# A change to a kernel

A Trainium2 kernel in Tile. Each change is traced through the code before it is run; then its result is given, and at the end why.

## The inputs

From the reference program:

~~~python
kernel_name = 'mk_gnn_resnorm_d1_gnn_r8_718a2d'
~~~

The reference program's inputs, by name, type and shape:

~~~text
x: float32 [6250, 64]
src: int32 [206250]
dst: int32 [206250]
edge_attr_64: float32 [206250, 64]
L0_gnn_Wq: float32 [3, 64, 64]
L0_gnn_bq: float32 [3, 64]
L0_gnn_Wk: float32 [3, 64, 64]
L0_gnn_bk: float32 [3, 64]
L0_gnn_Wv: float32 [3, 64, 64]
L0_gnn_bv: float32 [3, 64]
L0_gnn_We: float32 [3, 64, 64]
L0_gnn_Ws: float32 [3, 64, 64]
L0_gnn_bs: float32 [3, 64]
L0_gnn_ln_gamma: float32 [2, 64]
L0_gnn_ln_beta: float32 [2, 64]
~~~

## The kernel

This version passes the check below. Parts that the changes do not touch are left out, as marked.

~~~python
from collections import deque
from contextlib import ExitStack
from functools import partial
import concourse.bass as bass
import concourse.tile as tile
from concourse import mybir
from concourse.bass import ds
from concourse.masks import make_identity
from concourse._compat import with_exitstack
F32 = mybir.dt.float32
I32 = mybir.dt.int32
BF16 = mybir.dt.bfloat16
# ... lines 13 to 18 left out
P = 128
D = 64
L = 3
T = 4
CH = T * P
BIG = 1.0e30
M_INIT = -1.0e20
NONE = 1.0e6
EPS = 1e-5
W = 32
BITS = 5
FAR = 2.0**100
GS = 4
LB = 4
TC = 6
CE = TC * P
HT = TC // 2
HE = HT * P
FB = 4
KB = 4
WB = 8
NW = 8
WT = 2
NP = NW // WT
QUOTA = P // 2 // WT
CELLS = 2 * NW - 1
HALF = NW // 2
# ... lines 46 to 53 stand in the diff
LATER = (1, 4, 8)
SPREAD = 9
@with_exitstack
def general_path(
    ctx: ExitStack,
    tc: tile.TileContext,
    x: bass.AP,
    src: bass.AP,
    dst: bass.AP,
    ea: bass.AP,
    Wq: bass.AP,
    bq: bass.AP,
    Wk: bass.AP,
    bk: bass.AP,
    Wv: bass.AP,
    bv: bass.AP,
    We: bass.AP,
    Ws: bass.AP,
    bs: bass.AP,
    gamma: bass.AP,
    beta: bass.AP,
    out: bass.AP,
):
    nc = tc.nc
    N = out.shape[0]
    NB = x.shape[0] // P
    NC = dst.shape[0]
    GS = 4
    groups = [(g, min(GS, NB - g)) for g in range(0, NB, GS)]
    J = -(-NC * NB // P)
    const = ctx.enter_context(tc.tile_pool(name="const", bufs=1))
    dram = ctx.enter_context(tc.tile_pool(name="dram", bufs=1, space=bass.MemoryType.DRAM))
    state = ctx.enter_context(tc.tile_pool(name="state", bufs=1))
    psum = ctx.enter_context(tc.tile_pool(name="psum", bufs=2, space=bass.MemoryType.PSUM))
    def ps(tag):
        return psum.tile([P, 512], F32, tag=tag, name=f"ps_{tag}")
# ... lines 90 to 93 left out
    for i, (w, b) in enumerate(((Wv, bv), (Wk, bk), (Ws, bs))):
        cols = slice(i * D, (i + 1) * D)
        nc.sync.dma_start(wcat[:, :, cols], w.rearrange("l i o -> i l o"))
        nc.scalar.dma_start(bcat[:, :, cols], b.partition_broadcast(P))
# ... lines 98 to 114 left out
    nc.scalar.dma_start(gb[:, :, 0, :], gamma.partition_broadcast(P))
    nc.scalar.dma_start(gb[:, :, 1, :], beta.partition_broadcast(P))
# ... lines 117 to 128 left out
    with tc.tile_pool(name="plan", bufs=1) as plan:
        NK = -(-NC // P)
        rows = plan.tile([P, NK, CH], I32, name="rows")
        first = plan.tile([P, NK], F32, name="first")
        last = plan.tile([P, NK], F32, name="last")
        nc.vector.memset(first, NONE)
        nc.vector.memset(last, -1.0)
        for k in range(NK):
            n = min(P, NC - k * P)
            nc.sync.dma_start(rows[:n, k, :], dst[k * P : k * P + n, :])
            nc.vector.tensor_reduce(first[:n, k : k + 1], rows[:n, k, :], AX.X, ALU.min)
            nc.vector.tensor_reduce(last[:n, k : k + 1], rows[:n, k, :], AX.X, ALU.max)
        nc.vector.tensor_scalar(first, first, -float(P), None, ALU.add)
        base = plan.tile([P, NB], F32, name="base")
        nc.gpsimd.iota(base, pattern=[[P, NB]], base=0, channel_multiplier=0, allow_small_or_imprecise_dtypes=True)
        chunk = plan.tile([P, NK], F32, name="chunk")
        nc.gpsimd.iota(chunk, pattern=[[P, NK]], base=0, channel_multiplier=1, allow_small_or_imprecise_dtypes=True)
        c_lo = plan.tile([P, NK], F32, name="c_lo")
        nc.vector.tensor_scalar(c_lo, chunk, -NONE, None, ALU.add)
        c_hi = plan.tile([P, NK], F32, name="c_hi")
        nc.vector.tensor_scalar(c_hi, chunk, 1.0, None, ALU.add)
        p_lo, p_hi = ps("a"), ps("s")
        for k in range(NK):
            has = plan.tile([P, NB], F32, tag="has", bufs=2, name="has")
            nc.vector.tensor_scalar(has, base, first[:, k : k + 1], None, ALU.is_gt)
            nc.vector.scalar_tensor_tensor(has, base, last[:, k : k + 1], has, ALU.is_le, ALU.mult)
            for col, p in ((c_lo, p_lo), (c_hi, p_hi)):
                m = plan.tile([P, NB], F32, tag="m", bufs=4, name="m")
                nc.vector.tensor_scalar(m, has, col[:, k : k + 1], None, ALU.mult)
                nc.tensor.transpose(p[:NB, k * P : (k + 1) * P], m, ident)
        span = plan.tile([NB, 3], F32, name="span")
# ... lines 160 to 164 left out
        ones = plan.tile([NB, P], F32, name="ones")
        nc.vector.memset(ones, 1.0)
        spread = plan.tile([NB, 2, P], F32, name="spread")
        nc.vector.tensor_scalar(spread[:, 0, :], ones, span[:, 0:1], None, ALU.mult)
        nc.vector.tensor_scalar(spread[:, 1, :], ones, span[:, 2:3], None, ALU.mult)
        upto = plan.tile([NB, NB], F32, name="upto")
        nc.gpsimd.memset(upto, 1.0)
        nc.gpsimd.affine_select(
            out=upto, in_=upto, compare_op=ALU.is_ge, fill=0.0, base=0, pattern=[[1, NB]], channel_multiplier=-1
# ... lines 174 to 177 left out
        end = plan.tile([P, NB], F32, name="end")
        nc.vector.tensor_copy(end, p_end[:, :NB])
        shift = plan.tile([P, NB], F32, name="shift")
        nc.vector.tensor_copy(shift, p_first[:, :NB])
        step = plan.tile([P, NB], F32, name="step")
# ... lines 183 to 185 left out
        pair = plan.tile([P, J], F32, name="pair")
        nc.gpsimd.iota(pair, pattern=[[1, J]], base=0, channel_multiplier=J, allow_small_or_imprecise_dtypes=True)
        of_b = plan.tile([P, J], F32, name="of_b")
        nc.vector.memset(of_b, 0.0)
        of_c = plan.tile([P, J], F32, name="of_c")
        nc.vector.tensor_scalar(of_c, pair, shift[:, 0:1], None, ALU.add)
        for b in range(NB - 1):
            past = plan.tile([P, J], F32, tag="past", bufs=2, name="past")
            nc.vector.tensor_scalar(past, pair, end[:, b : b + 1], None, ALU.is_ge)
            nc.vector.tensor_tensor(of_b, of_b, past, ALU.add)
            nc.vector.scalar_tensor_tensor(of_c, past, step[:, b : b + 1], of_c, ALU.mult, ALU.add)
        both = plan.tile([P, J, 2], I32, name="both")
# ... lines 198 to 204 left out
    total = nc.values_load(
# ... lines 206 to 208 left out
        skip_runtime_bounds_check_because="a sum of NB counts of at most NC each",
# ... lines 210 to 225 left out
    for layer in range(L):
        table = dram.tile([NB * P, 2 * D], F32, name=f"table{layer}")
        with tc.tile_pool(name=f"node{layer}", bufs=2) as work:
            for g, n in groups:
# ... lines 230 to 260 left out
        with tc.tile_pool(name=f"ahead{layer}", bufs=1) as ahead, tc.tile_pool(name=f"edge{layer}", bufs=2) as work:
            def load(pipe, iv):
                c = nc.values_load(
# ... lines 264 to 267 left out
                    skip_runtime_bounds_check_because="pairs of a block run from its first chunk to its last",
                )
                feat = pipe.intermediate_tile([P, T, 3 * D], F32, name="feat")
# ... lines 271 to 273 left out
                for t in range(T):
                    nc.gpsimd.indirect_dma_start(
                        out=feat[:, t, : 2 * D],
                        out_offset=None,
                        in_=table[:, :],
                        in_offset=bass.IndirectOffsetOnAxis(ap=idx[:, t : t + 1], axis=0),
                    )
                nc.sync.dma_start(to, dst[ds(c, 1), :].to_broadcast([P, CH]))
                nc.sync.dma_start(feat[:, :, 2 * D :], ea[ds(c, 1)].rearrange("o (t p) d -> p (o t) d", p=P))
                return feat, to, idx
            def attend(pipe, iv, loaded):
                feat, to, _ = loaded
# ... lines 286 to 297 left out
                for t in range(T):
                    nc.tensor.transpose(pt[:, t * P : (t + 1) * P], feat[:, t, D:], ident)
# ... lines 300 to 329 left out
                for t in range(T):
                    vals = feat[:, t, :].rearrange("p (a d) -> p a d", d=D)[:, 0:3:2, :]
# ... lines 332 to 340 left out
        with tc.tile_pool(name=f"post{layer}", bufs=2) as work:
# ... lines 342 to 344 left out
            for g, n in groups:
# ... lines 346 to 371 left out
    with tc.tile_pool(name="end", bufs=1) as work:
# ... lines 373 to 410 left out
):
    nc = tc.nc
    N = out.shape[0]
    NB = x.shape[0] // P
    tiles = dst.shape[0] * T
    NT = (tiles - 1) // (LB * TC)
    REST = tiles - NT * LB * TC
    assert NT > LEAD[0] and REST <= TC
    NC = NT * LB + 1
    NK = -(-NC // P)
# ... lines 421 to 424 left out
    groups = [(g, min(GS, end - g)) for g in range(0, end, GS)] + [(end, NB - end)]
    done = []
    for g, n in groups:
# ... lines 428 to 431 left out
    units = [(k * LB, LB) for k in range(NT)] + [(NT * LB, 1)]
    batches = units
    def size(k):
        return TC if k < NT else REST
    const = ctx.enter_context(tc.tile_pool(name="const", bufs=1))
    dram = ctx.enter_context(tc.tile_pool(name="dram", bufs=1, space=bass.MemoryType.DRAM))
    state = ctx.enter_context(tc.tile_pool(name="state", bufs=1))
    inputs = ctx.enter_context(tc.tile_pool(name="inputs", bufs=1))
    feats = ctx.enter_context(tc.tile_pool(name="feats", bufs=FB))
    tos = ctx.enter_context(tc.tile_pool(name="tos", bufs=2))
    turns = ctx.enter_context(tc.tile_pool(name="turns", bufs=1))
    ahead = ctx.enter_context(tc.tile_pool(name="ahead", bufs=3))
    work = ctx.enter_context(tc.tile_pool(name="work", bufs=2))
    small = ctx.enter_context(tc.tile_pool(name="small", bufs=3))
    gates = ctx.enter_context(tc.tile_pool(name="gates", bufs=4 * LB))
    nodes = ctx.enter_context(tc.tile_pool(name="nodes", bufs=2))
    early = ctx.enter_context(ExitStack())
    sorts = early.enter_context(tc.tile_pool(name="sorts", bufs=2))
    psum = [early.enter_context(tc.tile_pool(name="psum0", bufs=1, space=bass.MemoryType.PSUM))]
    stock = [early.enter_context(tc.tile_pool(name="picks0", bufs=2))]
    bank_of = {"node": "g", "s0": "s", "s1": "s", "w0": "p", "w1": "p"}
    def ps(use):
        tag = bank_of.get(use, use)
        wide = 2 if len(psum) > 1 and tag == "x" else 1
        return psum[-1].tile(
            [P, wide * 512], F32, tag=tag, name=f"ps_{tag}", bufs={"a": 2, "x": len(psum)}.get(tag, 1)
        )
    U0 = LEAD[0]
    STEP = -(-(N - WB * P) // (NW - 1))
    assert WB * P < 2 * STEP and (NW - 1) * STEP + WB * P <= NB * P
    parts = [inputs.tile([P, 2, HALF * WB, D], F32R, name="parts")]
# ... lines 463 to 473 stand in the diff
    maskS = dram.tile([NT, P, CE], BF16, name="maskS")
    keyS = dram.tile([NT, NP, LB, P], FP16, name="keyS")
    skS = [dram.tile([P, NB, D + 1], F32, name=f"skS{i}") for i in range(L)]
    xts = [x] + [dram.tile([NB * P, D], F32, name=f"x{i}") for i in range(1, L)]
    HEAD = U0 * LB * TC
    src_a = const.tile([P, HEAD], I32, name="src_a")
    nc.sync.dma_start(src_a, src[:, :HEAD])
    src_b = const.tile([P, tiles], I32, name="src_b")
    loaded = {}
    filled = {}
    def fetch(layer, k):
        c0, m = batches[k]
        feat = feats.tile([P, LB * TC * 2 * D], F32, name="feat")
        if layer or placed(layer, k):
            half = feat[:, LB * TC * D :]
            if layer and placed(layer, k):
                nc.sync.dma_start(half, eaP[k])
            else:
                filled[k] = half
            feat = feat.rearrange("p (h c t d) -> p c t h d", h=2, c=LB, d=D)
        else:
            feat = feat.rearrange("p (c t h d) -> p c t h d", h=2, c=LB, d=D)
        if not placed(layer, k):
            n = m * size(k)
            e0 = k * LB * CE
            nc.sync.dma_start(
                feat.rearrange("p c t h d -> p (c t) h d")[:, :n, 1]
                if layer == 0
                else half[:, : n * D].rearrange("p (t d) -> p t d", d=D),
                ea[e0 : e0 + n * P].rearrange("(t p) d -> p t d", p=P),
            )
# ... lines 505 to 523 stand in the diff
            return src_a, i
        return src_b, i
    def gather_all(layer, k):
        for c in range(batches[k][1]):
            gather(layer, k, c, *indices(layer, k, c))
    pending = []
    def await_turn(layer, k):
        pending.extend((layer, k, c) for c in range(batches[k][1]))
    def release(layer, upto, copy=nc.vector.tensor_copy):
        while pending and pending[0][0] == layer and pending[0][1] * LB + pending[0][2] < upto:
            layer, k, c = pending.pop(0)
            index, i = indices(layer, k, c)
            n = size(k)
            gate = gates.tile([P, TC], I32, name="gate")
            copy(gate[:, :n], index[:, i : i + n])
            gather(layer, k, c, gate, 0)
    ident = const.tile([P, P], F32, name="ident")
    make_identity(nc, ident)
    count = const.tile([P, 1], F32, name="count")
    nc.gpsimd.iota(count, pattern=[[0, 1]], base=0, channel_multiplier=1, allow_small_or_imprecise_dtypes=True)
    spot = const.tile([P, HT], F32, name="spot")
    nc.gpsimd.iota(
        spot, pattern=[[P, HT]], base=NW * QUOTA, channel_multiplier=1, allow_small_or_imprecise_dtypes=True
# ... lines 547 to 551 left out
    rows = [start[:, k * CE : (k + 1) * CE].bitcast(I32) for k in range(NK)]
    nc.vector.memset(rows[NK - 1], N)
    for k in range(NK):
        n = min(P, NC - k * P)
        whole = min(n, NT * LB - k * P)
        e0 = k * P * CE
        nc.sync.dma_start(rows[k][:whole, :], dst[e0 : e0 + whole * CE].rearrange("(c e) -> c e", e=CE))
        if whole < n:
            e0 += whole * CE
            nc.sync.dma_start(
                rows[k][whole:n, : REST * P], dst[e0 : e0 + REST * P].rearrange("(c e) -> c e", e=REST * P)
            )
        if not k:
            nc.scalar.dma_start(src_b, src)
# ... lines 566 to 578 left out
    nc.scalar.dma_start(sb[:, :, :D], bs.partition_broadcast(P))
# ... lines 580 to 583 left out
    entered = {g: rows_of(g, n) for g, n in groups[:2]}
# ... lines 585 to 592 left out
    assert 5 * NC <= 4 * GS * R and NC <= GS * P
# ... lines 594 to 599 left out
    def locate(k, m):
        half = HE // 4 if k else HE // 2
        for i in range(CE // half):
            at = slice(k * CE + i * half, k * CE + (i + 1) * half)
            if k:
                room = sorts.tile([P, HE], F32, name="turned", bufs=3)
            else:
                room = sorts.tile([P, CE], F32, name="eT")
            place = room[:, :half]
            bits = room[:, half : half + (BITS + 1) * half // 2].bitcast(BF16)
# ... lines 610 to 628 left out
    code = nodes.tile([P, GS * P], F32, name="qs", bufs=1)[:, : 2 * P]
# ... lines 630 to 632 left out
        for at in (j * (BITS + 1), P + j * W):
# ... lines 634 to 645 left out
    for k in range(NK):
        n = min(P, NC - k * P)
        nc.vector.tensor_reduce(span[:n, k, 0:1], rows[k][:n, :], AX.X, ALU.min)
        nc.vector.tensor_reduce(span[:n, k, 1:2], rows[k][:n, :], AX.X, ALU.max)
# ... lines 650 to 656 left out
    def mask_out(k):
        n = min(P, NC - k * P)
        nc.vector.tensor_scalar(
            start[:n, k * CE : (k + 1) * CE], rows[k][:n], float(N), span[:n, k, 0:1], ALU.min, ALU.subtract
        )
    eq = const.tile([D, L, P], F32, name="eq")
    be = const.tile([P, L], F32, name="be")
    def widen(i):
# ... lines 665 to 667 left out
        room = nodes.tile([P, GS * P], F32, name="qs", bufs=1)
        e, wqT = room[:D, :P], room[:D, P : P + D]
# ... lines 670 to 686 left out
    def judge():
        for _ in range(3):
            yield
        first, last = ends[:, :, 0], ends[:, :, 1]
# ... lines 691 to 695 left out
        for (g, n), c in zip(groups, done):
# ... lines 697 to 699 left out
        nc.vector.tensor_tensor(odd[:, 0, :], limit, first, ALU.is_gt)
        yield
        nc.vector.memset(limit, float((GS - 1) * P))
        for k in range(2, len(groups) + 1):
            nodes_ready = (groups[k][0] - 1) * P if k < len(groups) else NB * P
            nc.vector.memset(limit[:, LB * k :], float(nodes_ready))
            yield
        nc.vector.tensor_tensor(odd[:, 1, :], first, limit, ALU.is_gt)
        nc.vector.tensor_tensor(odd[:, 0, :], odd[:, 0, :], odd[:, 1, :], ALU.max)
        yield
        nc.vector.scalar_tensor_tensor(odd[:, 1, :], last, -float(W), first, ALU.add, ALU.is_ge)
        nc.vector.tensor_tensor(odd[:, 0, :], odd[:, 0, :], odd[:, 1, :], ALU.max)
        yield
        nc.vector.scalar_tensor_tensor(
            odd[:, 1, : NC - 2], first[:, : NC - 2], float(W), first[:, 2:], ALU.add, ALU.is_gt
# ... lines 715 to 722 left out
    NG = -(-NT * LB // GC)
    few = const.tile([1, NW, NG], F32, name="few")
# ... lines 725 to 731 left out
    odd = const.tile([P, GC * TC], BF16, name="odd")
    kbs = const.tile([P, NT, NP, LB], mybir.dt.uint8, name="kbs")
    four = const.tile([P, KB], F32, name="four")
    shift = const.tile([P, TC, 2], F32, name="shift")
    stamps = [const.tile([P, LB * TC, W], BF16, name=f"stamp{i}") for i in range(2)]
    def tools():
# ... lines 738 to 742 left out
        for j in range(2):
            nc.vector.tensor_scalar(
                second, count, float(P // WT), float(STEP), ALU.is_lt if j else ALU.is_ge, ALU.mult
            )
            nc.vector.tensor_scalar(shift[:, :NP, j], ruler[:, :NP], float(WT * STEP), second, ALU.mult, ALU.add)
        nc.vector.memset(odd, 0.0)
        nc.vector.memset(odd.rearrange("p (c j s) -> p c j s", j=2, s=TC)[:, :, 1], 1.0)
        nc.vector.memset(bound[:, 0:1], -1.0)
        nc.vector.memset(bound[:, CELLS:], FAR)
        nc.vector.tensor_scalar(bound[:, 1:CELLS:2], ruler[:, 1:NW], float(STEP), None, ALU.mult)
        nc.vector.tensor_scalar(
            bound[:, 2:CELLS:2], ruler[:, : NW - 1], float(STEP), float(WB * P), ALU.mult, ALU.add
        )
        nc.vector.memset(left[:, 0], 0.0)
        at = [ident[:, i::W] for i in range(ROW_K + 1)]
# ... lines 758 to 769 left out
    def mark(g):
        c0 = g * GC
        m = min(GC, NT * LB - c0)
        n = m * TC
        H = 2 * m
        k, r0 = c0 // P, c0 % P
        S = src_b[:, c0 * TC : c0 * TC + n]
        misc = sorts.tile([P, ROWS, GC * TC], BF16, name="misc", bufs=3)[:, :, :n]
        pos = sorts.tile([P, GC * TC], F32, name="pos", bufs=3)[:, :n]
        room = sorts.tile([P, NW + 2, GC * TC], F32, name="spare", bufs=1)
        spare = room[:, :, :n]
        wide = room[:, :NW].rearrange("p r c -> p (r c)")
        past = wide.bitcast(BF16).rearrange("p (q i h) -> p q i h", q=2 * NW, i=HT)[:, :, :, :H]
        ranks = wide.bitcast(FP16).rearrange("p (i q h) -> p i q h", q=2 * NW, i=HT)[:, :, :, :H]
        kinds = sorts.tile([P, CELLS, HT, 2 * GC], BF16, name="kinds", bufs=1)[:, :, :, :H]
        flags = sorts.tile([P, 4, GC * TC], BF16, name="flags", bufs=1)
        adds = flags.rearrange("p r (i h) -> p r i h", i=HT)[:, :, :, :H]
        used = -(-CELLS * 2 * GC // (GC * TC))
        sofar = room[0:1, used:NW].rearrange("o r c -> o (r c)")[:, : NW * H]
        sofar = sofar.rearrange("o (w h) -> o w h", w=NW)
        by = "p (h i) -> p h i"
        across = "p (h i) -> p i h"
        r, u, v = spare[:, NW], spare[:, NW + 1], spare[:, 0]
# ... lines 793 to 801 left out
        nc.vector.tensor_tensor(adds, past[:, 1:NW:2], past[:, NW + 1 :: 2], ALU.add)
# ... lines 803 to 809 left out
        tally = room[0:1, :used].rearrange("o r c -> o (r c)")[:, : CELLS * H]
# ... lines 811 to 815 left out
        for w in range(NW):
# ... lines 817 to 820 left out
            if w < NW - 1:
# ... lines 822 to 825 left out
        nc.vector.tensor_scalar(over[:, 1:CELLS:2], sofar[:, : NW - 1], 0.0, None, ALU.min)
        yield
        nc.vector.tensor_reduce(few[:, : NW - 1, g], over[:, 2:CELLS:2], AX.X, ALU.min)
        nc.vector.tensor_reduce(few[:, NW - 1 :, g], sofar[:, NW - 1 :], AX.X, ALU.min)
# ... lines 830 to 838 left out
        nc.vector.tensor_tensor(
            ranks[:, :, : NW - 1], ranks[:, :, : NW - 1], ranks[:, :, NW:CELLS], ALU.add
        )
        yield
        nc.vector.tensor_tensor(ranks[:, :, :4], ranks[:, :, :4], ranks[:, :, 4:NW], ALU.add)
# ... lines 844 to 858 left out
        wide = spare[:, 1]
# ... lines 860 to 865 left out
        which, turned = spare[:, 2].bitcast(I32), spare[:, 3]
# ... lines 867 to 875 left out
        whole = [spare[:, 2 + i].bitcast(I32) for i in range(2)]
# ... lines 877 to 879 left out
        nc.vector.scalar_tensor_tensor(v, u, -float(STEP), S, ALU.mult, ALU.add)
        yield
        nc.vector.scalar_tensor_tensor(whole[1], back, float(STEP), v, ALU.mult, ALU.add)
# ... lines 883 to 897 left out
        place = pn[:, : TC * wide].rearrange("p (t c) -> p c t", t=TC)[:, r0 - w0 : r0 - w0 + m]
        for t in range(TC):
# ... lines 900 to 905 left out
        nc.vector.tensor_copy(v.rearrange("p (c t) -> p c t", t=TC), place)
# ... lines 907 to 938 left out
    class Move:
# ... lines 940 to 945 left out
        def impress(self):
            misc, self.pos = marks[self.c0 // GC]
            self.at = (self.c0 % GC) * TC
            spots = slice(self.at, self.at + LB * TC)
            nc.scalar.copy(self.stamp[:, :, :BITS], misc[:, :BITS, spots].rearrange("p r c -> p c r"))
            nc.scalar.copy(
                self.stamp[:, :, ROW_P : ROW_K + 1], misc[:, BITS:, spots].rearrange("p r c -> p c r")
            )
        def hit(self, h, c, t):
            hit = sorts.tile([P, HE], BF16, name="hit", bufs=15)
            at = self.at + c * TC + h * HT + t
            nc.vector.tensor_scalar(hit, ruler, self.pos[:, at : at + 1], None, ALU.is_equal)
            self.hits[h, c, t] = hit
        def products(self, h, i):
            if i:
                pm = self.pm = ps("m")
                for t in range(HT):
                    for c in range(LB):
                        nc.tensor.matmul(
                            pm[c * W : (c + 1) * W, :HE],
                            self.stamp[:, c * TC + h * HT + t, :],
# ... lines 967 to 996 left out
        def across(self, i, h):
# ... lines 998 to 1002 left out
            if placed(0, self.k):
                eN = filled[self.k][:, 2 * i * TC * D : 2 * (i + 1) * TC * D]
# ... lines 1005 to 1009 left out
            kept = eaP[self.k, :, 2 * i * TC * D : 2 * (i + 1) * TC * D]
# ... lines 1011 to 1026 left out
        def index(self):
            k = self.k
            n = NP
            pi = ps("g")[:, : TC * 3 * LB].rearrange("p (t v c) -> p t v c", t=TC, v=3)
            pk = ps("m")[:LB, : n * P].rearrange("c (t h e) -> c t h e", t=n, h=2)
            those = self.to[:, : n * P].rearrange("p (t h e) -> p t h e", t=n, h=2)
            for h in range(2):
                nc.tensor.matmul(pk[:, :, h], keyc[:, h], those[:, :, h], start=True, stop=True)
            for t in range(TC):
# ... lines 1036 to 1042 left out
            mine = src_b[:, k * LB * TC : (k + 1) * LB * TC]
            nc.vector.tensor_tensor(
                mine.rearrange("p (c j t) -> p t c j", j=2, t=TC),
                pi[:, :, 0].rearrange("p t (c j) -> p t c j", j=2),
                shift.unsqueeze(2).to_broadcast([P, TC, LB // 2, 2]),
# ... lines 1048 to 1055 left out
            nc.scalar.dma_start(keyS[k].rearrange("t c e -> c t e"), key)
            moved.add(k)
        def put(self, h, i, t):
            if (h, i, t) == (0, 0, 0):
                self.index()
# ... lines 1061 to 1068 left out
    def sorter():
        ks = list(range(U0, NT))
        for k, at in enumerate(LATER):
            ks.insert(at, k)
        assert U0 == len(LATER) and LATER[0]
        moves = [Move(k, n) for n, k in enumerate(ks)]
        marked = []
        for move in moves:
            g = move.c0 // GC
            if g not in [a for a, _ in marked]:
                marked.append((g, move))
        todo = [part for move in moves for part in move.parts]
        steps = [(part, t) for part in todo for t in range(HT)]
        for part in todo[:4]:
# ... lines 1083 to 1086 left out
        for stage in range(2):
            todo[0].prepare(stage)
# ... lines 1089 to 1098 left out
        for n, move in enumerate(moves):
            if marked and (n + AHEAD >= len(moves) or marked[0][1] in moves[: n + AHEAD + 1]):
                for _ in marking:
                    pass
                marking = mark(marked.pop(0)[0])
            for s in range(n * 4 * HT, (n + 1) * 4 * HT):
                part, t = steps[s]
                if part is move.parts[3] and not t and n + 1 < len(moves):
                    for _ in marking if moves[n + 1].c0 // GC not in marks else ():
                        pass
# ... lines 1109 to 1122 left out
                if q + 1 < len(todo):
                    todo[q + 1].prepare(t)
                    weave()
                if t == 1 and q and q + 3 < len(todo):
                    todo[q + 3].load()
# ... lines 1128 to 1140 left out
    def weave(n=1):
        while n and woven:
            woven.popleft()[1]()
            n -= 1
    held = []
    lacking = []
    def split(w, y, first=0):
        at = w % HALF * WB + first
# ... lines 1149 to 1151 left out
    def range_of(layer, w):
        return xts[layer][w * STEP : w * STEP + WB * P, :].rearrange("(j p) d -> p j d", p=P)
    def divide():
        for w in range(HALF):
            ys = [nodes.tile([P, GS, D], F32, name="y") for _ in range(WB // GS)]
            for i, y in enumerate(ys):
                nc.sync.dma_start(y, range_of(0, w)[:, i * GS : (i + 1) * GS])
            yield
            for i, y in enumerate(ys):
                split(w, y, i * GS)
            yield
    SLOTS = NK * CE // (WB * D)
    def reload(layer):
        if held and (len(held) > 1 or not lacking):
            split(*held.pop(0))
        if not lacking:
            return
        w = lacking[0]
        if all((layer - 1, g) in written for g, _ in groups if g * P < w * STEP + WB * P):
            lacking.pop(0)
            y = start[:, w % SLOTS * WB * D :][:, : WB * D].rearrange("p (j d) -> p j d", d=D)
            nc.sync.dma_start(y, range_of(layer, w))
            held.append((w, y))
    class Picker:
        def __init__(self, layer):
# ... lines 1177 to 1183 stand in the diff
            self.quarter = 0
            self.swaps = []
            self.late = []
            self.ready = set(keys)
        def aim(self):
            while self.free and self.todo and (self.layer, self.todo[0][0]) in self.ready:
                k, t = self.todo.pop(0)
                n = 2 * sum(t < most for most in self.plan[k]) * P
                if k not in self.which:
                    m = NP * LB
                    which = small.tile([P, m, KB], F32, name="which", bufs=2)
                    nc.vector.tensor_tensor(
                        which,
                        kbs[:, k].rearrange("p v c -> p (v c)").unsqueeze(2).to_broadcast([P, m, KB]),
                        four[:, :KB].unsqueeze(1).to_broadcast([P, m, KB]),
                        ALU.is_equal,
                    )
# ... lines 1201 to 1207 stand in the diff
                    )
                self.hots[k, t] = at, hot
# ... lines 1210 to 1217 stand in the diff
        def evacuate(self):
            if not self.late:
                return
            k, pair, t, m, px, which = self.late.pop()
            found = loaded[self.layer, k][:, 2 * pair : 2 * pair + 2, t : t + m, 0]
            which = which.rearrange("p (t c) b -> p c t b", c=LB)[:, 2 * pair : 2 * pair + 2, t : t + m]
            px = px.rearrange("p t c b d -> p c t b d")
            def choose(b):
                if not b:
                    nc.vector.tensor_copy(found, px[:, :, :, 0])
                    return
                nc.vector.copy_predicated(
                    found,
                    which[:, :, :, b].bitcast(I32).unsqueeze(3).to_broadcast([P, 2, m, D]),
                    px[:, :, :, b],
                )
                if b == KB - 1 and t + m == self.plan[k][pair]:
                    self.swaps.append((k, pair, t + m))
            woven.extend((pair, partial(choose, b)) for b in range(KB))
            if self.layer or len(opened) > 1:
                weave(KB)
        def flush(self):
            self.evacuate()
            weave(len(woven))
            self.swap()
        def picks(self, k):
            room = 2 if self.layer else 1
# ... lines 1245 to 1251 stand in the diff
                if not self.layer:
                    weave(len(woven))
                    self.swap()
                self.aim()
                bank = "x" if self.layer else "ysyp"[self.quarter]
                px = ps(bank)[:, : m * 512].rearrange("p (t c b d) -> p t c b d", t=m, c=2, b=KB)
                for t in range(t0, t0 + m):
                    at, hot = self.hots[k, t]
                    for v in range(2):
                        w = t * WT + v
                        those, b0 = parts[w // HALF], w % HALF * WB
                        for h in range(NH):
                            for i in range(2):
                                nc.tensor.matmul(
                                    px[:, t - t0, v].rearrange("p b d -> p (b d)"),
                                    hot[:, h, (2 * pair + v) * P : (2 * pair + v + 1) * P],
                                    those[:, i, b0 + h * KB : b0 + (h + 1) * KB, :].rearrange("p b d -> p (b d)"),
                                    start=(h == 0 and i == 0),
                                    stop=(h == NH - 1 and i == 1),
                                )
                    if not any(t < more for more in self.plan[k][pair + 1 :]):
                        self.free.append(self.hots.pop((k, t))[0])
                self.late.append((k, pair, t0, m, px, self.which[k]))
                if self.layer:
                    due = len(self.swaps)
                    self.evacuate()
                    self.swap(len(self.swaps) - due)
                self.aim()
                yield
            self.which.pop(k, None)
    def late():
        for g, n in groups + [(NB, 1)]:
# ... lines 1284 to 1288 left out
            if g == 0:
                nc.scalar.dma_start(ve[:D], Wv.rearrange("l i o -> i l o"))
                nc.scalar.dma_start(ve[D:P], We.rearrange("l i o -> i l o"))
                nc.scalar.dma_start(bvb, bv.partition_broadcast(P))
                nc.scalar.dma_start(gb[:, :, 0, :], gamma.partition_broadcast(P))
                nc.scalar.dma_start(gb[:, :, 1, :], beta.partition_broadcast(P))
# ... lines 1295 to 1310 left out
        qs = nodes.tile([P, GS * P], F32, name="qs", bufs=1)
# ... lines 1312 to 1319 left out
        skip = nodes.tile([P, GS, D + 1], F32, name="skip", bufs=1)[:, :n]
# ... lines 1321 to 1329 left out
    def norm(t, n, i, more=False):
# ... lines 1331 to 1339 left out
        if more:
# ... lines 1341 to 1351 left out
    def finish(layer, g, n):
# ... lines 1353 to 1363 left out
        if not at_end and g + 2 * GS > NB:
            for _ in range(3):
# ... lines 1366 to 1421 left out
        if layer < L - 1:
# ... lines 1423 to 1425 left out
            nc.sync.dma_start(
                xts[layer + 1][g * P : (g + n) * P, :].rearrange("(j p) d -> p j d", p=P), y
            )
            written.add((layer, g))
# ... lines 1430 to 1435 left out
        ex = stock[0].tile([P, GS, D], F32, name="ex", bufs=1)[:, :n]
# ... lines 1437 to 1456 left out
    ending = []
    written = set()
    def advance(those=None):
        those = active if those is None else those
        for g in list(those):
            if next(g, those) is those:
                those.remove(g)
    class Unit:
        def __init__(self, layer, c, m):
            self.layer, self.c, self.m = layer, c, m
            self.rows = m * W
# ... lines 1468 to 1483 left out
        def uncode(self):
            n = self.m * (BITS + 1)
            to = self.mask
            for cols in self.halves:
                w = cols.stop - cols.start
                pc = ps("a")
                nc.tensor.matmul(pc[: self.rows, :w], codeT[:n, : self.rows], to[:n, cols], start=True, stop=True)
                nc.scalar.copy(self.mask[: self.rows, cols], pc[: self.rows, :w])
        def ask(self):
            self.b = []
            for j in range(self.m):
                b = nc.values_load(
# ... lines 1496 to 1499 left out
                    skip_runtime_bounds_check_because="the least of a chunk's nodes, NB*128 at most",
# ... lines 1501 to 1503 left out
        def feat(self, j):
            return loaded[self.layer, self.k][:, j]
        def across(self):
# ... lines 1507 to 1509 left out
            for _ in range(self.m if self.layer else 1):
                self.more()
        def more(self):
# ... lines 1513 to 1515 left out
            if self.layer and j == LB - 1:
                self.featT.append(stock[0].tile([P, CE], F32, name="fourth", bufs=2))
# ... lines 1518 to 1528 left out
        def turn(self, j):
            self.more()
            if self.plain:
                for cols in self.halves:
                    pt = ps("a")
                    w = cols.stop - cols.start
                    for t in range(w // P):
                        rows = self.feat(j)[:, cols.start // P + t].rearrange("p h d -> p (h d)")
                        nc.tensor.transpose(pt[:, t * P : (t + 1) * P], rows, ident)
# ... lines 1538 to 1541 left out
            assert 2 * n == self.tiles
            rows = self.feat(j)[:, :, 0].rearrange("p t d -> p (t d)")
            for t in range(n):
                nc.tensor.transpose(pt[:, t * P : (t + 1) * P], rows[:, 2 * t * D : 2 * (t + 1) * D], ident)
# ... lines 1546 to 1550 left out
        def scores(self, h):
            n, cols = self.rows, self.halves[h]
            w = cols.stop - cols.start
            p_s = ps(f"s{h}")
            for j in range(self.m):
                rows = slice(j * W, (j + 1) * W)
                nc.tensor.matmul(p_s[rows, :w], self.q[:, rows], self.featT[j][:, cols], start=True, stop=True)
            self.scored = p_s
        def most(self, h):
            n, cols = self.rows, self.halves[h]
            w = cols.stop - cols.start
            p_s = self.scored
            if h and self.plain and self.k >= NT:
                self.turned(0, False)
            if not h:
                self.part = work.tile([P, R], F32, name="part", bufs=3)
                self.prob = work.tile([P, CE], F32, name="prob", bufs=1)
                self.top = small.tile([P, 2], F32, name="most")
# ... lines 1569 to 1582 left out
        def powers(self):
            n = self.rows
# ... lines 1585 to 1592 left out
        def weights(self, h):
            n, cols = self.rows, self.halves[h]
# ... lines 1595 to 1599 left out
            if not h:
                self.probT = work.tile([P, TC, P], F32, name="probT", bufs=1)
            nc.scalar.copy(self.probT[:, t0 : t0 + m, :n], p_t[:, :, :n])
        def sums(self):
            p_g = ps("g")[:, :P]
            batch = loaded[self.layer, self.k]
            for t in range(self.tiles):
                for j in range(self.m):
                    rows = slice(j * W, (j + 1) * W)
                    nc.tensor.matmul(
                        p_g[rows, :].rearrange("n (h d) -> n h d", h=2),
                        self.probT[:, t, rows],
                        batch[:, j, t],
# ... lines 1613 to 1615 left out
            nc.scalar.copy(self.part[: self.rows, :P], p_g[: self.rows, :])
        def store(self, half=None):
            for j in range(self.m):
                if half is not None and j // 2 != half:
                    continue
# ... lines 1621 to 1624 left out
    first = begin(*groups[0])
    next(first)
# ... lines 1627 to 1630 left out
    def opening():
# ... lines 1632 to 1634 left out
        next(first, None)
# ... lines 1636 to 1639 left out
        for _ in first:
            yield
        for _ in rest:
# ... lines 1643 to 1648 left out
        active.extend((begin(*groups[1]), divide(), late(), judge()))
        advance()
    starting = opening()
    while not opened:
# ... lines 1653 to 1656 left out
    for _ in starting:
        pass
    waiting = [begin(g, n) for g, n in groups[2:]]
# ... lines 1660 to 1665 left out
    rooms = [(0, k) for k in range(2, FB)]
    def serve():
        while rooms:
            layer, k = rooms[0]
            if k < NU:
                if not (layer, k) in loaded:
                    fetch(layer, k)
                if not layer and placed(0, k) and k not in moved:
                    return
                await_turn(layer, k)
            elif layer + 1 < L and k - NU < FB:
                if not layer and k - NU not in crossed:
                    return
                fetch(layer + 1, k - NU)
            rooms.pop(0)
    def room(layer, k):
        rooms.append((layer, k))
        serve()
    def move(n):
        for _ in range(n):
            next(sorting, None)
# ... lines 1687 to 1699 stand in the diff
            self.layer = layer
            self.todo = list(zip(done, groups))
            self.stored = self.summed = 0
            self.halved = -1
        def sums(self, u):
            if u < 0:
                return
            chunks[self.layer, u].sums()
            self.summed = u + 1
        def refill(self, u):
            if u >= 0:
                room(self.layer, u + FB)
        def weights(self, u, h):
            if u >= 0:
                chunks[self.layer, u].weights(h)
        def products(self, u, h):
            if u >= 0:
                chunks[self.layer, u].scores(h)
        def most(self, u, h):
            if u >= 0:
                chunks[self.layer, u].most(h)
# ... lines 1721 to 1723 left out
        def scores(self, u, h):
            self.products(u, h)
            self.most(u, h)
# ... lines 1727 to 1732 left out
        def store(self):
# ... lines 1734 to 1737 left out
            while self.todo and self.todo[0][0] <= ended:
                ending.append(finish(self.layer, *self.todo.pop(0)[1]))
    def step(n=1):
        for _ in range(n):
            advance()
    current = [0]
    def close_up(n=1):
        step(n)
        for _ in range(n):
            advance(ending)
        if lacking or held:
# ... lines 1749 to 1753 left out
    for layer in range(L):
        line = Line(layer)
# ... lines 1756 to 1758 left out
        if not layer:
            picker = Picker(layer)
        for u in range(NU - 2):
            this = chunks[layer, u]
            picking = picker.batch(u + 1)
            n = len(picker.picks(u + 1))
# ... lines 1765 to 1769 left out
            for j in range(LB):
                picker.quarter = j
# ... lines 1772 to 1777 left out
                if j == 0 and layer:
                    line.most(u - 1, 0)
                if j == 1 and layer:
                    line.products(u - 1, 1)
                    line.most(u - 1, 1)
# ... lines 1783 to 1797 left out
                if not layer:
                    move(1)
                    if j == 1 and placed(0, u + 1):
                        line.most(u - 1, 1)
                        line.powers(u - 1)
                    move(pace - pace // 2 - 1)
                    if j == 0:
                        line.most(u - 1, 0)
                    for _ in range(b - a):
                        next(picking, None)
                    move(pace // 2)
                    picker.evacuate()
                if j == 0:
                    if not layer:
                        line.products(u - 1, 1)
                        if not placed(0, u + 1):
                            line.most(u - 1, 1)
# ... lines 1815 to 1829 left out
            assert next(picking, None) is None
            if any(not pair for _, pair, *_ in picker.swaps) or any(not pair for pair, _ in woven):
                picker.flush()
            picker.ready.update(keys)
            picker.aim()
            for k in range(u + 2, u + 4):
                decode(layer, k)
        picker.flush()
        more = layer + 1 < L
        for _ in sorting:
            pass
        serve()
        assert not picker.todo and not picker.hots
        if more:
            current[0] = layer
            lacking.extend(range(WT * max(depth(max(PICKS[layer + 1])))))
            if not layer:
                early.close()
                psum.append(ctx.enter_context(tc.tile_pool(name="psum", bufs=1, space=bass.MemoryType.PSUM)))
                bank_of.update({"g": "p", "node": "a", "s1": "p", "w0": "s"})
                stock[0] = ctx.enter_context(tc.tile_pool(name="picks", bufs=2))
                parts.append(stock[0].tile([P, 2, HALF * WB, D], F32R, name="parts", bufs=1))
# ... lines 1852 to 1854 left out
        full = chunks[layer, u]
        line.sums(u - 2)
        line.refill(u - 2)
        line.scores(u - 1, 0)
        full.turn(0)
        free(u, 0)
        line.scores(u - 1, 1)
        ask(layer, u + 1)
        last = chunks[layer, u + 1]
        last.across()
        last.shade()
        close_up()
        full.turn(1)
        free(u, 1)
        line.store()
        line.weights(u - 1, 0)
        close_up()
        full.turn(2)
        free(u, 2)
        line.weights(u - 1, 1)
        full.turn(3)
# ... lines 1876 to 1881 stand in the diff
        line.sums(u - 1)
# ... lines 1883 to 1890 stand in the diff
        line.weights(u, 0)
        line.weights(u, 1)
        close_up()
        line.scores(u + 1, 0)
        line.scores(u + 1, 1)
        line.sums(u)
        line.store()
        close_up()
        line.weights(u + 1, 0)
        line.weights(u + 1, 1)
        close_up()
        line.sums(u + 1)
        line.store()
        close_up()
# ... lines 1905 to 1914 stand in the diff
            chunks[layer + 1, 0].shade()
        while active or len(ending) > 1:
            close_up()
        while ending and (not more or (layer, groups[-1][0]) not in written):
            close_up()
        if more:
            assert all((layer, g) in written for g, n in groups)
            for k in range(FB):
                if (layer + 1, k) not in loaded:
                    fetch(layer + 1, k)
                if k:
# ... lines 1926 to 1933 stand in the diff
        irregular = pool.tile([1, 1], I32, name="irregular")
        with tc.manual_schedule(engines={ENG.PE, ENG.DVE, ENG.Activation, ENG.SP, ENG.Pool}):
            main_path(tc, *args, irregular)
        flag = nc.values_load(irregular[0:1, 0:1], min_val=0, max_val=1, skip_runtime_bounds_check_because="a comparison")
        with tc.If(flag > 0):
            general_path(tc, *args)
_W = ["Wq", "bq", "Wk", "bk", "Wv", "bv", "We", "Ws", "bs", "ln_gamma", "ln_beta"]
def kernel(**inputs):
    import numpy as np
    import concourse.bacc as bacc
    from concourse.bass_utils import run_bass_kernel_spmd
    x, src, dst, ea = (np.asarray(inputs[n]) for n in ("x", "src", "dst", "edge_attr_64"))
    N, E = x.shape[0], src.shape[0]
    NP, NC = -(-N // P) * P, -(-E // CH)
    EP = NC * CH
    arrays = {
        "x": np.concatenate([x, np.zeros((NP - N, D), x.dtype)]),
        "src": np.ascontiguousarray(
            np.concatenate([src, np.zeros(EP - E, src.dtype)]).reshape(NC, T, P).transpose(2, 0, 1).reshape(P, NC * T)
        ),
        "dst": np.concatenate([dst, np.full(EP - E, NP, dst.dtype)]).reshape(NC, CH),
# ... lines 1955 to 1966 left out
~~~

## The check

Each version is built for the chip and then run in the instruction-level simulator with its race detector on. The run must end, and the outputs must be finite and agree with the reference within bounds. A version can fail by a data race, a semaphore race, a deadlock, NaN or inf, wrong values, a read of memory that it has not written, or a refusal by the build. The simulator fills memory that was never written with NaN and refuses most reads of bytes that still belong to an earlier tile. Tile gives a tile its slot at its first write; tiles of one tag take their slots in the order in which the code first writes them, while other ready work may be reordered; a deadlock over slots is found when the kernel is built.

## Change 1, to the kernel above

~~~diff
--- before.py
+++ after.py
@@ -46,8 +46,7 @@
 GC = 16
 ROWS = 8
 PICKS = ((8,), (14,), (14,))
-FIRST = 6
-FEW = 12
+EARLY = 3
 LEAD = (3, 0, 0)
 NH = WB // KB
 AHEAD = 3
@@ -463,11 +462,13 @@
     start = turns.tile([P, NK * CE], F32, name="start")
     def placed(layer, k):
         return k < NT and (layer > 0 or k >= U0)
+    def below(layer, k):
+        return NP - 1 if layer and k < EARLY else 0
     def picked(layer, k):
         if not placed(layer, k) or k < LEAD[layer]:
             return 0
-        if layer and k < FIRST:
-            return FEW
+        if layer and k < EARLY:
+            return NP * LB
         return 2 if layer == 0 and k <= len(groups) // 2 else PICKS[layer][k % len(PICKS[layer])]
     eaS = dram.tile([NC, D, CE], F32, name="eaS")
     eaP = dram.tile([NT, P, LB * TC * D], F32, name="eaP")
@@ -505,19 +506,26 @@
         loaded[layer, k] = feat
     def depth(n):
         return [(n // 2 + 1 - pair) // 2 for pair in range(LB // 2)]
-    def spots(n):
-        return [(c, t) for c in range(LB) for t in range(depth(n)[c // 2])]
+    def spots(layer, k):
+        most = depth(picked(layer, k))
+        return [(c, t) for c in range(LB) for t in range(most[c // 2])]
+    def fill(layer, k, c, t, index, i, rows):
+        nc.gpsimd.indirect_dma_start(
+            out=loaded[layer, k][:, c, t, 0],
+            out_offset=None,
+            in_=rows,
+            in_offset=bass.IndirectOffsetOnAxis(ap=index[:, i : i + 1], axis=0),
+        )
     def gather(layer, k, c, index, i):
-        feat = loaded[layer, k]
         for t in range(size(k)):
-            if (c, t) in spots(picked(layer, k)):
-                continue
-            nc.gpsimd.indirect_dma_start(
-                out=feat[:, c, t, 0],
-                out_offset=None,
-                in_=xts[layer][:, :],
-                in_offset=bass.IndirectOffsetOnAxis(ap=index[:, i + t : i + t + 1], axis=0),
-            )
+            if (c, t) not in spots(layer, k):
+                fill(layer, k, c, t, index, i + t, xts[layer][:, :])
+    def gather_early(layer, k):
+        reach = (WT * below(layer, k) - 1) * STEP + WB * P
+        assert all((layer - 1, g) in written for g, _ in groups if g * P < reach)
+        for c in range(LB):
+            for t in range(below(layer, k)):
+                fill(layer, k, c, t, src_b, (k * LB + c) * TC + t, xts[layer][:reach, :])
     def indices(layer, k, c):
         i = (k * LB + c) * TC
         if not layer and k < U0:
@@ -1177,7 +1185,8 @@
             self.layer = layer
             self.room = 4 if layer else 2
             self.plan = {k: depth(picked(layer, k)) for k in range(len(batches)) if picked(layer, k)}
-            self.todo = [(k, t) for k in self.plan for t in range(self.plan[k][0])]
+            self.low = {k: below(layer, k) for k in self.plan}
+            self.todo = [(k, t) for k in self.plan for t in range(self.low[k], self.plan[k][0])]
             self.free = list(range(self.room))
             self.hots = {}
             self.which = {}
@@ -1201,7 +1210,7 @@
                     self.which[k] = which
                 at = self.free.pop(0)
                 hot = stock[0].tile([P, NH, LB * P], F32R, name=f"hot{at}", bufs=1)[:, :, :n]
-                first = t * LB * P
+                first = (t - self.low[k]) * LB * P
                 for h in range(NH):
                     nc.vector.tensor_scalar(
                         hot[:, h], keys[self.layer, k][:, first : first + n], rank[:, h : h + 1], None, ALU.is_equal
@@ -1210,8 +1219,9 @@
         def swap(self, left=0):
             while len(self.swaps) > left:
                 k, pair, n = self.swaps.pop(0)
-                those = loaded[self.layer, k][P // 2 :, 2 * pair : 2 * pair + 2, :n, 0]
-                spare = stock[0].tile([P, n, D], F32, name="swap", bufs=2 if self.layer else 1)[P // 2 :]
+                low = self.low[k]
+                those = loaded[self.layer, k][P // 2 :, 2 * pair : 2 * pair + 2, low:n, 0]
+                spare = stock[0].tile([P, n - low, D], F32, name="swap", bufs=2 if self.layer else 1)[P // 2 :]
                 nc.scalar.copy(spare, those[:, 0])
                 nc.scalar.copy(those[:, 0], those[:, 1])
                 nc.scalar.copy(those[:, 1], spare)
@@ -1245,7 +1255,7 @@
             return [
                 (pair, t, min(room, most - t))
                 for pair, most in enumerate(self.plan.get(k, ()))
-                for t in range(0, most, room)
+                for t in range(self.low[k], most, room)
             ]
         def batch(self, k):
             for pair, t0, m in self.picks(k):
@@ -1687,13 +1697,14 @@
             serve()
     keys = {}
     def decode(layer, k):
-        n = picked(layer, k) if k < NT else 0
+        low = LB * below(layer, k)
+        n = picked(layer, k) - low if k < NT else 0
         if n and (layer, k) not in keys and (layer or k in moved):
             room = max(PICKS[layer]) * P
             keys[layer, k] = stock[0].tile([P, room], FP16, name="keys")
             nc.sync.dma_start(
                 keys[layer, k][:, : n * P],
-                keyS[k].rearrange("t c e -> (t c e)")[: n * P].partition_broadcast(P),
+                keyS[k].rearrange("t c e -> (t c e)")[low * P : (low + n) * P].partition_broadcast(P),
             )
     class Line:
         def __init__(self, layer):
@@ -1876,6 +1887,8 @@
         free(u, 3)
         free(u, 4)
         assert not pending
+        if more:
+            gather_early(layer + 1, 0)
         close_up()
         line.scores(u, 0)
         line.scores(u, 1)
@@ -1883,8 +1896,7 @@
         line.store()
         line.refill(u - 1)
         if more:
-            picker = Picker(layer + 1)
-            picker.aim()
+            gather_early(layer + 1, 1)
         close_up()
         last.turn(0)
         last.uncode()
@@ -1905,10 +1917,9 @@
         line.refill(u)
         line.refill(u + 1)
         if more:
-            assert min(lacking, default=NW) >= WT * depth(picked(layer + 1, 0))[0]
-            for _ in picker.batch(0):
-                pass
-            picker.flush()
+            gather_early(layer + 1, 2)
+            picker = Picker(layer + 1)
+            picker.aim()
             decode(layer + 1, 2)
             ask(layer + 1, 0)
             chunks[layer + 1, 0].across()
@@ -1926,8 +1937,11 @@
                     await_turn(layer + 1, k)
                 else:
                     gather_all(layer + 1, k)
-            while ending:
+            while ending or lacking or held:
                 close_up()
+            for _ in picker.batch(0):
+                pass
+            picker.flush()
 def kernel_body(tc: tile.TileContext, *args):
     nc = tc.nc
     with tc.tile_pool(name="flag", bufs=1) as pool:
~~~

### Trace

1. The diff, hunk by hunk.
   - Constants: `FIRST`/`FEW` go and `EARLY = 3` comes in.
   - `below` is new, and `picked` gives `NP * LB` for layers above 0 with k < 3.
   - `spots(layer, k)`, `fill` and `gather_early` touch the `feat` tiles, `src_b` and `xts[layer][:reach]` on the GpSimd queue.
   - Picker: `self.low`, `todo`, the key offset `first`, the `swap` range and the `picks` range.
   - `decode`: a shifted slice of `keyS`.
   - Tail of a layer: three `gather_early` calls, a later `Picker`, and `batch(0)` moved to the very end behind `while ending or lacking or held`.

2. Counts. NP = 8//2 = 4 and LB = 4, so `picked` = 16. `depth(16)` = [(9-0)//2, (9-1)//2] = [4, 4]. `below` = 3.
   - t = 0..2 come from `gather_early`, 12 gathers per batch.
   - t = 3 comes from the picker for all four c.
   - t = 4, 5 come from `gather`, since `(c, t) not in spots`.
   - Every (c, t) is written exactly once. For k ≥ 3, 14 gives [4, 3] and low = 0, as the main loop did before for k ≥ 6.

3. Keys. `n` = 16 - 12 = 4, and the slice is `[12*P : 16*P]` of 16*P elements. The last two of those 16 were never read before (14 was the maximum). Were they written? `pk` is computed for all `n = NP` and all LB partitions, and the DMA fills `keyS[k].rearrange("t c e -> c t e")` whole. In `aim`, the width is 2*2*128 = 512 and `first = (3-3)*512 = 0`, which is the t = 3 row just loaded. The `keys` tile has room for 14*128. It fits.

4. `kbs` at (t = 3, c = 2, 3) is also a newly used value. The line writing `kbs` is left out. The `which` comparison already reads all 16 entries for each k, so unwritten bytes would already have been met. Its values come from the same index step that handles every t.

5. Are the `src_b` entries at t < 3 true node numbers in final position? `mine` is written for all TC, with `shift[:, :NP, j]` adding `WT*STEP*t` plus STEP where `count >= 64` for j = 0 and where `count < 64` for j = 1. That is window 2t or 2t+1 in unswapped position. The picker delivers window 2t+v in column v and then exchanges the upper 64 partitions between c and c+1, which reaches the same placement. So gathered rows must not be swapped, and `swap` now takes `low:n` = 3:4. `those[:, 0]` is [64, 1, 64], and `spare` is [P, 1, D] cut to 64 partitions. The shapes match, and the copies stay within ScalarE on SBUF.

6. Bounds of the restricted source. `reach` = (2*3-1)*STEP + 1024 = 5*STEP + 1024. The largest index at t = 2 lies in window 5, at most 5*STEP + 1023. It is inside.

7. DRAM ordering. The gathers read rows that the `finish` DMAs write on SP. Tile sees the slice `[:reach]` and the earlier writers overlapping it. The assert demands that every group with `g*P < reach` has already been traced. Later groups start at or above reach, so they do not touch the slice. The Trainium skill says a dependent DMA needs the completion semaphore, and Tile supplies it from this recorded access.

8. Could the assert fire at the build? The first call comes after units through u-2 are stored. The old code asserted `min(lacking) >= 6` some close_ups later, meaning window 5 was loaded under the same bound 5*STEP + 1024. `WB*P < 2*STEP` forces STEP > 512. With STEP 747, reach is 4759 of 6250 nodes, so the needed groups end near four fifths of the edges, while the call comes two or three units before the end. The chunk rule (at most W = 32 nodes per chunk) gives at least 40 units for such N, so several units of slack remain for `finish`. The yields of `finish` are left out, so some risk stays, but the printed lines point to it holding.

9. Do the feature tiles exist? u = NU-2. `refill(u-2)` rooms k = NU and fetches (layer+1, 0) before the first call. `refill(u-1)` precedes the second call. `refill(u)` and `refill(u+1)` precede the third. For layer 0 the `crossed` gate is cleared by `for _ in sorting: pass; serve()`. The old tile's last reader is `sums` of that unit, which precedes each refill. All waits of the gathers point backwards in program order, so the GpSimd queue closes no cycle.

10. Slots of `keys` (bufs 2). `decode(layer+1, 2)` now comes before `batch(0)` and reuses the slot of keys 0. Are those still to be read? The new `Picker` is followed at once by `aim()`. `todo` starts (0,3), (1,3), (2,3) with four free hots, and `ready` holds 0 and 1. Both are built into `hot0` and `hot1` before the decode, so nobody reads keys 0 afterwards. `which` (bufs 2) holds 0 and 1. The third comes at the end of u = 0, after the flushes of batches 0 and 1. At the next step keys 3 take the slot of keys 1, already consumed.

11. `batch(0)`: `picks` gives (0,3,1), (1,3,1). The hot is kept after pair 0 because 3 < 4, and freed after pair 1. `evacuate` compares t+m = 4 with `plan` = 4, so the swap is queued, and `flush` drains it. In the main loop `picks(1)` has length 2 and is exhausted, since n is taken from `len(picker.picks(u + 1))`.

12. Windows 6 and 7 are now needed by batch 0. `lacking` was extended to 8 windows. The loop runs until `lacking` and `held` are empty. All groups are asserted written, so it ends, and `parts` is complete before the first matmul. `parts` has no leftover reader, given `assert not picker.todo and not picker.hots`.

13. `across` and `shade` of the next chunk now precede the picks. The lines of `more` are left out. Apart from those in `swap`, the printed reads of the node half sit in `turn` and `sums`, both after `batch(0)`.

14. The riskiest new access is the early gather from a partly written `xts`. The `reach` slice together with the `written` assert closes it. The key slot reuse is closed by `picker.aim()` before the decode. The remaining doubt is the timing of that assert. The forecast is a pass.

Verdict before the run: it passes the check (chance of passing: 82 in 100).

### Result

The version passed the check. It also gave the right result on a Trainium2 chip.

## Why change 1 passed

A near version deadlocked:

~~~text
DeadlockException: Deadlock detected!
Tile keys_35200 (needed by I-35201, InstDMACopy from kernel.py::1705) is waiting for a slot of tag 'keys' (without tag= or offset=, a tile's tag is its name) of pool 'picks' (bufs=2); all of that tag's slots are held by keys_34725, keys_34727.
Tile ps_a_35375 (needed by I-35376, InstMatmult from kernel.py::1329) is waiting for a slot of tag 'a' of pool 'psum' (bufs=2); all of that tag's slots are held by ps_a_35327, ps_a_35333.
[cut]
~~~

From that version to this one:

~~~diff
--- before.py
+++ after.py
@@ -1920,4 +1920,5 @@
             gather_early(layer + 1, 2)
             picker = Picker(layer + 1)
+            picker.aim()
             decode(layer + 1, 2)
             ask(layer + 1, 0)
@@ -1937,5 +1938,4 @@
                 else:
                     gather_all(layer + 1, k)
-            picker.aim()
             while ending or lacking or held:
                 close_up()
~~~

The place most likely to break is the order around `decode(layer + 1, 2)`. `keys` tiles come from `stock[0]`, opened as pool `picks` with bufs=2, so batch 2's key tile needs a slot of batch 0 or 1. Those slots come free only after the `is_equal` reads in `aim`. The change calls `picker.aim()` just before the decode. `todo` starts (0, 3), (1, 3), (2, 3) and four hots are free, so both ready key tiles are read into `hot0` and `hot1` first.

The near version lacked that call and aimed only after both `close_up` loops and the fetches. Its message says that the keys tile at the `dma_start` of `decode` waits while keys_34725 and keys_34727 hold both slots. Under `tc.manual_schedule` the stuck copy likely holds up later SP work, such as the `dma_start` that stores `xts[layer + 1]`. The ps_a wait is likely another link, but the message is cut and does not show the whole cycle. The deciding rule comes from the message and the code: a third tile of a two-slot tag needs the last reads of one of the old tiles ahead of whatever waits on it.

The early gathers hold through the `written` assert and `[:reach]`. Windows 6 and 7 are ready by the end of the last loop, which also waits on `lacking or held`.

The trace in hindsight. Step 10 decided it, naming the exact order that the near version breaks. Two of its phrases are false. "after the flushes of batches 0 and 1": batch 1's printed flush is conditional, and after its two picks only the pair 1 swap is left, so the condition fails. What finishes `which` is the `evacuate` with `weave(KB)` after each pick. "At the next step keys 3": `range(u + 2, u + 4)` at u = 0 is 2, 3, so keys 3 is decoded in that same pass.

Step 8 leaned on unprinted `finish` yields; the build settles the assert's timing. Steps 4 and 13 rested on left-out lines, as did the claim in step 10 that `ready` holds 0 and 1. The pass settles step 4's doubt.

To carry over. When a change moves the reads of a rotating tag later, check that, where all its slots are held, the last reads of at least one of the old tiles are still written before the next tile of that tag is first written, especially where the engines' order is set by hand and that write shares a queue with stores that others need.
